# A change to a kernel

A Trainium2 kernel in raw Bass. Each change is traced through the code before it is run; then its result is given, and at the end why.

## The inputs

From the reference program:

~~~python
kernel_name = 'mk_xattn_ffn_d1_seqx_r2_d97cf2'
~~~

The reference program's inputs, by name, type and shape:

~~~text
x: float32 [8, 1024, 512]
ctx_1024: float32 [8, 2048, 512]
mask_BxS2_bf1: bool [8, 2048]
L0_xattn_Wq: float32 [512, 512]
L0_xattn_Wk: float32 [512, 512]
L0_xattn_Wv: float32 [512, 512]
L0_xattn_Wo: float32 [512, 512]
L0_xattn_bo: float32 [512]
L0_xattn_g1: float32 [512]
L0_xattn_b1: float32 [512]
L0_xattn_g2: float32 [512]
L0_xattn_b2: float32 [512]
L0_ffn_weight: float32 [512, 512]
L0_ffn_bias: float32 [512]
~~~

## The kernel

This version passes the check below. Parts that the changes do not touch are left out, as marked.

~~~python
from contextlib import ExitStack
import concourse.bass as bass
from concourse import mybir
F32, F16, F8, U8 = mybir.dt.float32, mybir.dt.float16, mybir.dt.float8e4, mybir.dt.uint8
ALU, ACT, AX = mybir.AluOpType, mybir.ActivationFunctionType, mybir.AxisListType
P = 128
def ds(start, n):
    return slice(start, start + n)
HALF = 512
EPS = 1e-5
MASK_K = MASK_Q = 60000.0
MAX_SCALE = 256.0
W_SCALE = 64.0
BLOCK = 32
FP6_MAX, SCALE_MIN = 7.5, 1e-30
FP8_STEP = 64.0
def apart(eng, mark):
    eng.sem_inc(mark, 1)
class Chain:
    def __init__(self, eng, sem, mark):
        self.eng, self.sem, self.mark, self.n = eng, sem, mark, 0
    def did(self, ins):
        ins.then_inc(self.sem, 1)
        self.n += 1
    def settle(self):
        self.eng.wait_ge(self.sem, self.n)
    def settle_apart(self):
        self.settle()
        apart(self.eng, self.mark)
def build(nc, x, ctx_in, mask, wqT, wkT, wvT, woT, bo, affine_in, w, wb, out):
    B, T, D = x.shape
    C = ctx_in.shape[1]
    H, HD = 16, D // 16
    CC = D // P
    G = H * HD // P
    J = P // HD
    assert (T, C, D, CC, G, J) == (1024, 2048, 512, 4, 4, 4)
    KT = C // P
    NU = 2 * G
    QT = HALF // P
    XCH, CCH = T // HALF, C // HALF
    NCH = XCH + CCH
    qk = lambda f: [("qk", f, i) for i in range(4)]
    vs = lambda f: [("v", f, i) for i in range(4)]
    FRONT = [p for f in range(NCH) for p in qk(f) + (vs(f) if XCH <= f < NCH - 2 else [])] + vs(NCH - 2) + vs(NCH - 1)
    PARTS = ((0, HD + 2, 2 * HD + 2), (2 * HD, 0, HD))
    MASK = (HD, 3 * HD)
    def piece(r, h):
        o, i = divmod(r, 4)
        return o // 2, 2 * (o % 2) + i // 2, 2 * h + i % 2
    HEAD = [(r, 0) for r in range(16)] + [(r, 1) for r in range(8, 16)]
    NHEAD = len(HEAD)
    DURING = dict(zip(FRONT[-18:], [2, 2] + [3, 3, 3, 3] + [3, 3, 2, 0] + [3, 3, 3, 3] + [3, 3, 3, 3]))
    TURN_AFTER = FRONT[-2]
    CALLS_FIRST = XCH
    NEXT_AT = (2, 6)
    CALLS = CCH + T // P + len(NEXT_AT)
    def call_x1(b, i):
        return b * CALLS + CALLS_FIRST + CCH + i + 1 + (sum(a < i for a in NEXT_AT) if b + 1 < B else 0)
    call_next = lambda b, i: call_x1(b, i) + 1
    turn_at = lambda f: 2 if f in (XCH - 1, XCH) else 1
    NB = D // BLOCK
    SCALE = float(HD) ** -0.5
    TT = T // P
    split_dram = nc.dram_tensor("weights_split", [P, 3 * CC * D], F32, kind="Internal").ap()
    wd_dram = nc.dram_tensor("ffn_weights_quantised", [P, CC * D], F32, kind="Internal").ap()
    levels = nc.dram_tensor("levels", [2, HALF], F16, kind="Internal").ap()
    mask_dram = nc.dram_tensor("mask_rows", [B, C], F16, kind="Internal").ap()
    nc.disable_value_cache = True
    with ExitStack() as es:
        sb = lambda name, shape, dt: es.enter_context(nc.sbuf_tensor(name, shape, dt))
        sem = lambda name: es.enter_context(nc.semaphore(name))
        KA = sb("keys_stacked", [P, H * C], F16)
        QA = sb("queries_stacked", [P, NU * J * HALF], F16)
        V = sb("values", [P, KT * D], F32)
        WO, WD = (sb(f"w{n}T", [P, CC, D], F32) for n in "od")
        W3 = sb("wkT_wvT_wqT", [P, 3 * CC * D], F32)
        split = lambda t: t.bitcast(F16).rearrange("p (s c d) -> p s c d", s=2, c=CC)
        WK, WV, WQ = (split(W3[:, CC * D * i:CC * D * i + CC * D]) for i in range(3))
        R = sb("region", [P, 8192], F32)
        T4 = [split(R[:, 2048 * i:2048 * i + 2048]) for i in range(2)]
        XB = [t.rearrange("p (n d) -> p n d", n=4) for t in (R[:, 4096:6144], V[:, 12 * D:16 * D])]
        KS = R[:, 6144:8192].bitcast(F16).rearrange("p (s g t) -> p s g t", s=2, g=G)
        PR = [R[:, 2048 * i:2048 * i + 2048] for i in range(4)]
        SUMS = [W3[:, J * HALF * i:J * HALF * (i + 1)] for i in range(3)] + \
            [sb("sums3", [P, J * HALF], F32)[:, :], WD[:, :, :].rearrange("p c d -> p (c d)")]
        AO = QA[:, :].bitcast(F32)
        AO_UNIT = J * HALF // 2
        X1 = R[:, 0:4096].rearrange("p (i d) -> p i d", i=TT)
        XD = [V[:, D * i:D * i + D] for i in range(2)]
        XDT = [V[:, D * (2 + i):D * (3 + i)].rearrange("p (c t) -> p c t", c=CC) for i in range(2)]
        RL = sb("row_sums_inverse", [P, HALF], F32)
        TF = [RL[:, :], sb("tokens_full", [P, HALF], F32)[:, :]]
        TF_FIRST = [V[:, D * i:D * i + D] for i in (6, 7)]
        Y8 = [RL[:, P * i:P * i + P].bitcast(F8) for i in range(2)]
        bo_all, wb_all = V[:, 4 * D:5 * D], V[:, 5 * D:6 * D]
        ident = sb("ident", [P, P], F32)
        ones = sb("ones", [P, HD], F32)
        zeros = sb("zeros", [HD, P], F16)
        spare = sb("spare", [P, 4], F32)
        affine = sb("affine", [P, 4, CC], F32)
        stats = sb("stats", [P, 4, 6], F32)
        mv = sb("mean_var", [P, 4, 2], F32)
# ... lines 104 to 115 left out
        PS = es.enter_context(nc.psum_tensor("banks", [P, 8, HALF], F32))
        MXB = [PS[:, 0:2, :], PS[:, 2:4, :]]
        bank = lambda c: PS[:, c, :]
        OB, LB = bank(6), bank(7)
        PJB = [OB, LB]
        TURN = PS[0:J * QT, 4, 0:P]
        def score_bank(tile, j):
            if tile < 8:
                return bank(4 + j % 2), 2
            slot = 4 * (tile - 8) + j + ((tile, j) >= (10, 2))
            return bank((7, 4, 5)[slot % 3]), 2 if tile == 10 and j >= 2 else 3
        def buffers(n):
            return [(0, 1, 2, 3, 4), (3, 1, 0, 2, 4), (2, 1, 3, 0, 4)][n % 3]
# ... lines 129 to 168 left out
        s_on = sem("unit_row_sums_copied")
        s_inv = sem("row_sums_inverted")
        s_an = sem("unit_normalised")
        s_xl = [sem(f"residual_loaded{i}") for i in range(2)]
        s_xb = sem("residual_biased")
# ... lines 174 to 189 left out
        def _(e):
            x_chunks = lambda b: x[ds(b, 1)].rearrange("a (c n p) d -> p (a c) n d", p=P, n=4)
            def tokens(c, src):
                e.dma_start(XB[c % 2], src).then_inc(s_x[c % 2], 16)
# ... lines 194 to 213 left out
            for par in range(2):
                for a in range(H // 2):
                    e.dma_start(KA[MASK[par] + 1:MASK[par] + 2, ds((2 * a + par) * C, C)]
                                .rearrange("p (o t) -> p o t", t=HALF),
                                levels[0:1].rearrange("a (o t) -> a o t", o=1)
                                .broadcast_to([1, C // HALF, HALF])).then_inc(s_mk, 16)
            def projection_weights():
                e.dma_start(W3[:, :], split_dram).then_inc(s_wr, 16)
            e.wait_ge(s_wd, 16)
            projection_weights()
            for b in range(0, B):
                xb = x_chunks(b)
                cb = ctx_in[ds(b, 1)].rearrange("a (c n p) d -> p (a c) n d", p=P, n=4)
                def stack(c):
                    parts = (0, 0, 1) if c >= XCH else (0, 1, 0)
                    for h in range(2):
                        gs = slice(2 * h, 2 * h + 2)
                        e.wait_ge(s_k2, (b * NCH + c) * G + 2 * h + 2)
                        for i, part in enumerate(parts):
                            for j in range(J):
                                rows = ds(PARTS[j % 2][i], HD)
                                k0 = (c - XCH) * HALF
                                dst = KAv[rows, gs, j, k0:k0 + HALF] if c >= XCH else QAv[rows, gs, c, j, :]
                                e.dma_start(dst, KS[HD * j:HD * j + HD, part, gs, :]).then_inc(s_kd[h], 16)
                KAv = KA[:, :].rearrange("p (g j t) -> p g j t", g=G, j=J)
                QAv = QA[:, :].rearrange("p (g q j t) -> p g q j t", g=G, q=2, j=J)
                for par in range(2):
                    e.dma_start(KA[MASK[par]:MASK[par] + 1, :].rearrange("p (a j t) -> p a j t", j=2, t=C)[:, :, par],
                                mask_dram[ds(b, 1), :].rearrange("b (o t) -> b o t", o=1)
                                .broadcast_to([1, H // 2, C])).then_inc(s_mk, 16)
                for par in range(2):
                    e.dma_start(QA[MASK[par]:MASK[par] + 1, :]
                                .rearrange("p (a j t) -> p a j t", j=2, t=HALF)[:, :, par],
                                levels[1:2].rearrange("a (o t) -> a o t", o=1)
                                .broadcast_to([1, NU * J // 2, HALF])).then_inc(s_mk, 16)
                for c in range(NCH):
                    if c + 2 < NCH:
                        e.wait_ge(s_tp, b * (CC * NCH) + CC * (c + 1))
                        tokens(c, cb[:, c + 2 - XCH])
                    stack(c)
                for g in range(0, NU // 2):
                    for q in range(2):
                        e.wait_ge(s_mc, b * NU + 2 * g + q + 1)
                        for par in range(2):
                            for a in range(2):
                                row = QA[MASK[par] + 1:MASK[par] + 2, ds(((2 * g + q) * J + 2 * a + par) * HALF, HALF)]
                                e.dma_start(row.rearrange("o (r p) -> o r p", p=P),
                                            mT[q][ds(8 * par + QT * a, QT), :]).then_inc(s_mr, 16)
                e.wait_ge(s_pv, b * (NU * KT) + (NU - 1) * KT + 6 + 4)
                for row, src in ((bo_all, bo), (wb_all, wb)):
                    e.dma_start(row, src.rearrange("(a n) -> a n", a=1).broadcast_to([P, D])).then_inc(s_xl[0], 16)
                e.wait_ge(s_pv, b * (NU * KT) + NU * KT + 4)
                e.dma_start(SUMS[4], wd_dram).then_inc(s_fl, 16)
                for h in range(2):
                    e.dma_start(X1[:, 4 * h:4 * h + 4, :], xb[:, h]).then_inc(s_xl[h], 16)
                if b + 1 < B:
                    for c in range(2):
                        tokens(c, x_chunks(b + 1)[:, c])
                    projection_weights()
                ob = out[ds(b, 1)].rearrange("a (i p) d -> p (a i) d", p=P)
                for i in range(TT):
                    e.wait_ge(s_y, b * TT + i + 1)
# ... lines 276 to 282 left out
        def _(e):
# ... lines 284 to 289 left out
            e.memset(zeros[:, P // 2:P], 0.0).then_inc(s_mxd, 2)
            for i, (s, n) in enumerate(((s_oc, 1), (s_on, 1), (s_an, 1), (s_out[1], 16))):
                e.memset(spare[:, i:i + 1], 0.0).then_inc(s, n)
            e.memset(mhalf[:, :], -0.5).then_inc(s_pr, 2)
# ... lines 294 to 300 left out
            e.tensor_scalar(R[0:B, 1024:1024 + C // 2].bitcast(F16), R[0:B, 2048:2048 + C], MASK_K, -MASK_K,
                            ALU.mult, ALU.add).then_inc(s_msk, 1)
            def rstd(count, var=ve, out=rs):
                e.wait_ge(s_ve, count)
                e.tensor_tensor(out[:, :], var[:, :], mhalf[:, 0:var.shape[1]], ALU.pow).then_inc(s_rs, 1)
            for c in range(CALLS_FIRST):
                rstd(c + 1)
            e.wait_ge(s_mdr, 32)
            for b in range(0, B):
                def low_tokens(b, c, full):
                    for cc in range(CC):
                        e.wait_ge(s_te, b * (CC * NCH) + (CC * c + cc + 1))
                        e.tensor_tensor(T4[c % 2][:, 1, cc, :], full[cc % 2], T4[c % 2][:, 0, cc, :],
                                        ALU.subtract).then_inc(s_tl, 1)
                if b == 0:
                    low_tokens(0, 0, TF_FIRST)
                for c in range(NCH):
                    if c > 0:
                        low_tokens(b, c, TF)
                    if XCH <= c + 1 < NCH:
                        rstd(b * CALLS + (CALLS_FIRST + c + 2 - XCH))
                for g in range(0, G):
                    for q in range(2):
                        n = b * NU + 2 * g + q
                        def pair(p, dst):
                            i = 2 * (p % 2)
                            for h in range(2):
                                half = ds(2 * HALF * h, 2 * HALF)
                                e.wait_ge(s_ex, n * (KT * J) + (2 * p + 1) * J + 2 * h + 4)
                                e.tensor_tensor(SUMS[dst][:, half], PR[i][:, half], PR[i + 1][:, half],
                                                ALU.add).then_inc(s_pr, 1)
                        first, one, two, three, second = buffers(2 * g + q)
                        end = g == G - 1 and q == 1
                        late = b * (2 * NU - 2) + 2 * (2 * g + q)
                        def merge(i, p, src):
                            e.wait_ge(s_pr, n * 14 + 2 + 2 * (p + 1))
                            if i > 0:
                                e.wait_ge(s_acc, (3 * n + i) * 16)
                            e.dma_start(SUMS[first], SUMS[src], accum_op=ALU.add).then_inc(s_acc, 16)
                        def merge_late(i, p, src):
                            e.wait_ge(s_pr, n * 14 + 2 + 2 * (p + 1))
                            if i > 0:
                                e.wait_ge(s_ac2, (late + i) * 16)
                            e.dma_start(SUMS[second], SUMS[src], accum_op=ALU.add).then_inc(s_ac2, 16)
                        e.wait_ge(s_pv, n * KT + 4)
                        if n > 0:
                            e.wait_ge(s_acc, 3 * n * 16)
                        pair(0, first)
                        if g + q > 0:
                            e.wait_ge(s_ac2, (late - 1) * 16)
                        pair(1, one)
                        merge(0, 1, one)
                        e.wait_ge(s_pv, n * KT + 4 + 3)
                        pair(2, two)
                        if g + q > 0:
                            e.wait_ge(s_ac2, late * 16)
                        pair(3, three)
                        merge(1, 2, two)
                        e.wait_ge(s_pv, n * KT + 4 + 6)
                        if g + q == 0:
                            e.wait_ge(s_fs, 16)
                            if b > 0:
                                e.wait_ge(s_ff, b * TT)
                        pair(4, second)
                        e.wait_ge(s_acc, (3 * n + 1) * 16)
                        pair(5, one)
                        merge(2, 3, three)
                        if not end:
                            merge_late(0, 5, one)
                        pair(6, two)
                        if not end:
                            merge_late(1, 6, two)
                e.wait_ge(s_xl[0], b * 48 + 48)
                def out_bias(i):
                    if i == 4:
                        e.wait_ge(s_xl[1], b * 16 + 16)
                    e.tensor_tensor(X1[:, i, :], X1[:, i, :], bo_all, ALU.add).then_inc(s_xb, 1)
                def x1_rstd(i):
                    var, out, shift = ve1[i % 2], rs1[i % 2], nb1[i % 2]
                    e.wait_ge(s_ve, call_x1(b, i))
                    if i >= 2:
                        e.wait_ge(s_nz, b * TT + i - 1)
                    e.tensor_tensor(out[:, :], var[:, :], mhalf[:, 0:1], ALU.pow).then_inc(s_rn, 1)
                    e.wait_ge(s_rn, b * TT + i + 1)
                    e.tensor_scalar(shift[:, :], mv1[i % 2][:, 0:1], out[:, :], -1.0,
                                    ALU.mult, ALU.mult).then_inc(s_rs, 1)
                def full_size(i):
                    e.wait_ge(s_qd, b * TT + i + 1)
                    e.tensor_tensor(XD[i % 2].rearrange("p (k e) -> p k e", e=BLOCK),
                                    Y8[i % 2].rearrange("p (k e) -> p k e", e=BLOCK),
                                    scale64[i % 2][:, :].rearrange("p (k o) -> p k o", o=1)
                                    .broadcast_to([P, NB, BLOCK]), ALU.mult).then_inc(s_xd, 1)
                out_bias(0)
                out_bias(1)
                for i in range(TT + 1):
                    if i > 0:
                        full_size(i - 1)
                    if i < TT:
                        x1_rstd(i)
                    if i > 0:
                        e.tensor_tensor(X1[:, i - 1, :], X1[:, i - 1, :], wb_all, ALU.add).then_inc(s_fb, 1)
                    if i + 2 < TT:
                        out_bias(i + 2)
# ... lines 404 to 408 left out
        def _(e):
            ch = Chain(e, s_dve, s_aparts[2])
            def norm_stats(tiles, stats, mean_var, var, twice=False):
# ... lines 412 to 419 left out
                if twice:
                    e.tensor_scalar(var, mean_var[:, :, 1], 1 + EPS, EPS * EPS, ALU.mult, ALU.add).then_inc(s_ve, 1)
                else:
                    e.tensor_scalar(var, mean_var[:, :, 1], EPS, None, ALU.add).then_inc(s_ve, 1)
            def centre(dst, src, mean, rstd):
                return e.tensor_scalar(dst, src, mean, rstd, ALU.subtract, ALU.mult)
            def norm(c, b, call):
                tiles = [XB[c % 2][:, i, :] for i in range(4)]
                twice = c < XCH
                e.wait_ge(s_x[c % 2], b * (8 * NCH) + c // 2 * 16 + 16)
                yield from norm_stats(tiles, stats, mv, ve[:, :], twice)
                yield
                e.wait_ge(s_rs, call)
                for i in range(4):
                    ins = centre(tiles[i], tiles[i], mv[:, i, 0:1], rs[:, i:i + 1])
                    if twice and i == 1:
                        yield
                ins.then_inc(s_nx, 1)
            def fp6_small(t, y8, scale):
# ... lines 439 to 441 left out
                ch.settle()
                ch.did(e.tensor_scalar(qscale[:, :], amax[:, :], 1.0 / FP6_MAX, SCALE_MIN, ALU.mult, ALU.max))
                ch.settle()
                ch.did(e.reciprocal(inv64[:, :], qscale[:, :]))
                ch.did(e.tensor_scalar(scale[:, :], qscale[:, :], FP8_STEP, None, ALU.mult))
                ch.settle()
                ch.did(e.tensor_scalar(inv64[:, :], inv64[:, :], 1.0 / FP8_STEP, None, ALU.mult))
                ch.settle_apart()
                return e.tensor_tensor(yb, tb, inv64[:, :].rearrange("p (k o) -> p k o", o=1)
                                       .broadcast_to([P, NB, BLOCK]), ALU.mult, saturate=False)
            def fp6(t):
                ch.did(fp6_small(t, Y8[0], scale64[0]))
                ch.settle_apart()
                tb, yb = (v.rearrange("p (k e) -> p k e", e=BLOCK) for v in (t, Y8[0]))
                return e.tensor_tensor(tb, yb, scale64[0][:, :].rearrange("p (k o) -> p k o", o=1)
                                       .broadcast_to([P, NB, BLOCK]), ALU.mult)
            e.wait_ge(s_wf, 48)
            for i in range(3):
                e.wait_ge(s_wh, i + 1)
                vi = split(V[:, CC * D * i:CC * D * (i + 1)])
                e.scalar_tensor_tensor(vi[:, 1, :, :].rearrange("p c d -> p (c d)"), W3[:, CC * D * i:CC * D * (i + 1)],
                                       W_SCALE, vi[:, 0, :, :].rearrange("p c d -> p (c d)"),
                                       ALU.mult, ALU.subtract).then_inc(s_wl, 1)
            e.wait_ge(s_w, 16 * 4)
            for n in range(4):
                fp6(XB[0][:, n, :]).then_inc(s_xd, 1)
            def queries_tokens(b, calls):
                yield from norm(0, b, calls[0])
                yield
                yield from norm(1, b, calls[1])
            for _ in queries_tokens(0, (1, 2)):
                pass
            for b in range(B):
                def low_part(f, i):
                    j = FRONT.index(("qk", f, i))
                    e.wait_ge(s_k1, b * (NCH * G) + G * f + i + 1)
                    e.scalar_tensor_tensor(KS[:, 1, i, :], PJB[j % 2], 1.0 / W_SCALE, KS[:, 0, i, :],
                                           ALU.mult, ALU.subtract).then_inc(s_k2, 1)
                NH = 2 * J * QT * NU
                def reduce_half(idx, parity, buf, r, h):
                    e.wait_ge(s_mxf, b * NH + idx + 1)
                    a, t, c = piece(r, h)
                    e.tensor_reduce(mpart[:, buf, :, a, t, c], MXB[parity], AX.X, ALU.max).then_inc(s_mxd, 1)
                def max_row(idx, buf, r):
                    for h in range(2):
                        reduce_half(idx + h, h, buf, r, h)
                def maxima(buf, n, reduced):
                    e.wait_ge(s_mxd, b * NH + reduced + 2)
                    e.tensor_reduce(nmax[:, buf, :], mpart[:, buf].rearrange("p j a t c -> p (j a t) c"), AX.X, ALU.max, negate=True).then_inc(s_nm, 1)
                def unit(g, q, last):
                    n = 2 * g + q
                    idx = 2 * NHEAD + 32 * n
                    m = b * NU + n
                    def invert(m, t):
                        if t == 0:
                            e.wait_ge(s_on, m + 2)
                        part = RL[:, t * P:t * P + P]
                        inv = e.reciprocal(part, part)
                        if t == QT - 1:
                            inv.then_inc(s_inv, 1)
                    def normalise(m, n):
                        e.wait_ge(s_inv, m + 1)
                        ao = AO[:, ds(n * AO_UNIT, HALF)]
                        e.tensor_tensor(ao, ao, RL[:, :], ALU.mult).then_inc(s_an, 1)
                    end = last and q == 1
                    if not end:
                        for t in range(QT):
                            max_row(idx + 8 + 2 * t, 1 - q, QT + t)
                        maxima(1 - q, n + 1, idx + 16)
                    if last:
                        for t in range(QT):
                            invert(m - 1, t)
                        normalise(m - 1, n - 1)
                    if not last:
                        for t in range(QT):
                            max_row(idx + 16 + 2 * t, q, 2 * QT + t)
                        for t in range(QT):
                            max_row(idx + 24 + 2 * t, q, 3 * QT + t)
                            if n > 0 and t >= 2:
                                invert(m - 1, t - 2)
                        for t in range(QT):
                            max_row(idx + 32 + 2 * t, q, t)
                            if n > 0 and t < 2:
                                invert(m - 1, t + 2)
                            if n > 0 and t == 1:
                                normalise(m - 1, n - 1)
                    if end:
                        for t in range(QT):
                            invert(m, t)
                        normalise(m, n)
                done = 0
                for j, (p, f, i) in enumerate(FRONT):
                    if j > 0 and FRONT[j - 1][0] == "qk":
                        low_part(*FRONT[j - 1][1:])
                    if p == "qk" and i == 0:
                        parts = iter(())
                        if XCH <= f + 1 < NCH:
                            parts = norm(f + 1, b, b * CALLS + (CALLS_FIRST + f + 2 - XCH))
                        if turn_at(f) == 1:
                            next(parts, None)
                    if p == "qk":
                        next(parts, None)
                    for _ in range(DURING.get((p, f, i), 0)):
                        r, u = HEAD[done % NHEAD]
                        reduce_half(done, done % 2, u, r, done // NHEAD)
                        done += 1
                        if done == NHEAD + 16:
                            maxima(0, 0, NHEAD + 16)
                for t in range(QT):
                    max_row(2 * NHEAD + 2 * t, 1, t)
                for g in range(0, G - 1):
                    unit(g, 0, False)
                    unit(g, 1, False)
                unit(G - 1, 0, True)
                unit(G - 1, 1, True)
                parts = queries_tokens(b + 1, [call_next(b, i) for i in NEXT_AT]) if b + 1 < B else iter(())
                def x1_tile(i):
                    e.wait_ge(s_op, b * TT + i + 1)
                    e.wait_ge(s_xb, b * TT + i + 1)
                    e.tensor_tensor(X1[:, i, :], bank(i % 2), X1[:, i, :], ALU.add).then_inc(s_x1, 1)
                    e.wait_ge(s_x1, b * TT + i + 1)
                    if i >= 2:
                        e.wait_ge(s_rs, call_x1(b, i - 2))
                        e.wait_ge(s_nz, b * TT + i - 1)
                    for _ in norm_stats([X1[:, i, :]], stats1, mv1[i % 2][:, :].rearrange("p (i s) -> p i s", i=1),
                                        ve1[i % 2][:, :]):
                        pass
                def quantise(i):
                    e.wait_ge(s_nz, b * TT + i + 1)
                    if i >= 2:
                        e.wait_ge(s_xd, 4 + b * TT + i - 1)
                    fp6_small(XD[i % 2], Y8[i % 2], scale64[i % 2]).then_inc(s_qd, 1)
                def y_tile(i):
                    e.wait_ge(s_ff, b * TT + i + 1)
                    e.wait_ge(s_fb, b * TT + i + 1)
                    e.tensor_tensor(X1[:, i, :], bank(4 + i % 2), X1[:, i, :], ALU.add).then_inc(s_y, 1)
                for i in range(TT + 3):
# ... lines 579 to 584 left out
                    if i >= 1:
                        next(parts, None)
        @blk.scalar
        def _(e):
# ... lines 589 to 598 left out
            for b in range(0, B):
                def turned(b, c, buf, x_side, ccs=range(CC), full=TF, first_bank=4):
                    for cc in ccs:
                        k = CC * c + cc
                        e.wait_ge(s_tp, b * (CC * NCH) + k + 1)
                        if k >= 2:
                            e.wait_ge(s_tl, b * (CC * NCH) + k - 1)
                        for dst, done in ((full[cc % 2], s_tf), (T4[buf][:, 0, cc, :], s_te)):
                            e.activation(dst, bank(first_bank + cc % 2), ACT.Identity,
                                         bias=affine[:, 2 * x_side + 1, cc:cc + 1],
                                         scale=affine[:, 2 * x_side, cc:cc + 1]).then_inc(done, 1)
                def high_part(f, i, j):
                    if f > 0 and i % 2 == 0:
                        e.wait_ge(s_kd[i // 2], (b * NCH + f) * (16 * 3 * J))
                    e.wait_ge(s_pj, b * len(FRONT) + j + 1)
                    e.activation(KS[:, 0, i, :], PJB[j % 2], ACT.Copy, scale=1.0 / W_SCALE).then_inc(s_k1, 1)
                def value(f, i, j):
                    e.wait_ge(s_pj, b * len(FRONT) + j + 1)
                    e.activation(V[:, ds((4 * (f - XCH) + i) * D, D)], PJB[j % 2], ACT.Copy,
                                 scale=1.0 / W_SCALE).then_inc(s_vv, 1)
                def exps(m, g, k, u, halfway=None):
                    kt = 4 * k + u
                    e.wait_ge(s_pv, m * KT + kt + (2 if kt in (2, 3) else 1))
# ... lines 622 to 631 left out
                def turned_maxima(n, buf):
                    e.wait_ge(s_mt, b * NU + n + 1)
                    e.activation(mT[buf][:, :], TURN, ACT.Copy, scale=1.0 / MAX_SCALE).then_inc(s_mc, 1)
                def unit(g, q, last):
                    n = 2 * g + q
                    m = b * NU + n
                    end = last and q == 1
                    ng = g + q
                    def row_sums(m, steps):
                        e.wait_ge(s_an, m + 1)
                        e.wait_ge(s_pv, m * KT + 4 + steps)
                        e.activation(RL[:, :], LB, ACT.Copy).then_inc(s_on, 1)
                    def turned():
                        e.wait_ge(s_mr, 64 * (m + 1))
                        turned_maxima(n + 1, 1 - q)
                    for k in range(0, KT // 4 - 1):
                        for u in range(4):
                            kt = 4 * k + u + 1
                            halfway = None
                            if kt == 7 and n > 0:
                                halfway = lambda: row_sums(m - 1, KT + 6)
# ... lines 653 to 657 left out
                    def outputs():
                        e.wait_ge(s_po, m + 1)
                        e.activation(AO[:, ds(n * AO_UNIT, HALF)], OB, ACT.Copy).then_inc(s_oc, 1)
                    if not end:
                        exps(m + 1, ng, 0, 0, outputs)
# ... lines 663 to 665 left out
                if b == 0:
                    turned(0, 0, 0, 1, range(CC), TF_FIRST, 6)
                for j, (p, f, i) in enumerate(FRONT):
                    if p == "qk":
                        high_part(f, i, j)
# ... lines 671 to 676 left out
                    if (p, f, i) == TURN_AFTER:
                        turned_maxima(0, 0)
                exps(b * NU, 0, 0, 0)
                for g in range(0, G - 1):
                    unit(g, 0, False)
# ... lines 682 to 685 left out
                    if i >= 2:
                        k = i - 2
                        e.wait_ge(s_tt, 4 + b * TT + k + 1)
                        if k >= 2:
                            e.wait_ge(s_ff, b * TT + k - 1)
                        e.activation(XDT[k % 2], bank(2 + k % 2).rearrange("p (c t) -> p c t", c=CC),
                                     ACT.Copy).then_inc(s_tc, 1)
                    if i < TT:
                        e.wait_ge(s_rs, call_x1(b, i))
                        e.activation(XD[i % 2], X1[:, i, :], ACT.Identity, bias=nb1[i % 2][:, :],
                                     scale=rs1[i % 2][:, :]).then_inc(s_nz, 1)
                    if i == TT:
                        e.wait_ge(s_out[0], b * 64 + 64)
                    if i >= TT and b + 1 < B:
                        turned(b + 1, 0, 0, 1, range(2 * (i - TT), 2 * (i - TT) + 2), TF_FIRST, 6)
                apart(e, s_aparts[1])
        @blk.tensor
        def _(e):
            def turn(dst, src):
                for i in range(4):
                    mm = e.transpose(dst[:, i * P:i * P + P], src(i), ident[:, :])
                return mm
            e.wait_ge(s_id, 2)
            for n in range(4):
                e.wait_ge(s_xd, n + 1)
                if n >= 2:
                    e.wait_ge(s_tc, n - 1)
                turn(bank(n % 2), lambda c: XB[0][:, n, c * P:c * P + P]).then_inc(s_tt, 1)
            e.wait_ge(s_tc, 4)
            e.wait_ge(s_w, 16 * 4)
            for b in range(0, B):
                def turn_chunk(b, c, first_bank=4):
                    e.wait_ge(s_nx, b * NCH + c + 1)
                    if c == 1 and b > 0:
                        e.wait_ge(s_y, b * TT)
                    for cc in range(CC):
                        k = CC * c + cc
                        if k >= 2:
                            e.wait_ge(s_te, b * (CC * NCH) + k - 1)
                        turn(bank(first_bank + cc % 2), lambda i: XB[c % 2][:, i, cc * P:cc * P + P]).then_inc(s_tp, 1)
                        yield
                def contract(bank, lhs, rhs):
                    for cc in range(CC):
                        mm = e.matmul(bank, lhs(cc), rhs(cc), start=(cc == 0), stop=(cc == CC - 1))
                    return mm
                def contract_split(bank, lhs, rhs, beside, turning):
                    for cc in range(CC):
                        for i, (p, r) in enumerate(((0, 0), (0, 1), (1, 0))):
                            mm = e.matmul(bank, lhs(p, cc), rhs(r, cc), start=(cc == 0 and i == 0),
                                          stop=(cc == CC - 1 and i == 2))
                        if cc < CC - 1:
                            next(beside, None)
                        if cc % 2 == 0:
                            next(turning, None)
                    return mm
                def front():
                    if b == 0:
                        for _ in turn_chunk(0, 0, 6):
                            pass
                    e.wait_ge(s_wr, b * 16 + 16)
                    done = 0
                    def head(first, n):
                        for d in range(first, first + n):
                            if d in (0, NHEAD):
                                c = XCH + CCH // 2 if d == 0 else NCH
                                e.wait_ge(s_kd[0], (b * NCH + c) * (16 * 3 * J))
                            if d == 0:
                                e.wait_ge(s_mk, 16 * H + b * 64 + 64)
                            r, u = HEAD[d % NHEAD]
                            e.wait_ge(s_mxd, b * NH + (d + 1))
                            max_pair(d % 2, 0, u, r, d // NHEAD)
                            yield
                    for j, (p, f, i) in enumerate(FRONT):
                        if p == "qk" and i == 0:
                            e.wait_ge(s_tl, b * (CC * NCH) + CC * (f + 1))
                        if j >= 2:
                            p2, f2, i2 = FRONT[j - 2]
                            if p2 == "qk":
                                e.wait_ge(s_k2, b * (NCH * G) + G * f2 + i2 + 1)
                            else:
                                e.wait_ge(s_vv, b * KT + 4 * (f2 - XCH) + i2 + 1)
                        tok = T4[f % 2]
                        if p == "qk" and i == turn_at(f) and f + 1 < NCH:
                            turns = turn_chunk(b, f + 1)
                        turning = turns if p == "qk" and i - turn_at(f) in (0, 1) and f + 1 < NCH else iter(())
                        beside = head(done, DURING.get((p, f, i), 0))
                        done += DURING.get((p, f, i), 0)
                        if p == "qk":
                            W = WK if f >= XCH else WQ
                            contract_split(PJB[j % 2], lambda s, cc: W[:, s, cc, i * P:i * P + P],
                                           lambda s, cc: tok[:, s, cc, :], beside, turning).then_inc(s_pj, 1)
                        else:
                            contract_split(PJB[j % 2], lambda s, cc: tok[:, s, cc, i * P:i * P + P],
                                           lambda s, cc: WV[:, s, cc, :], beside, turning).then_inc(s_pj, 1)
                        if (p, f, i) == TURN_AFTER:
                            turn_maxima(b * NU, 0)
                NH = 2 * J * QT * NU
                STR = 3 * HD + 2
                def max_pair(parity, g, q, r, h):
                    a, t, c = piece(r, h)
                    for i in range(2):
                        rows = ds(2 * HD * i, HD + 1)
                        mm = e.matmul(MXB[parity][:, i, :],
                                      QA[rows, ds(((2 * g + q) * J + 2 * a + i) * HALF + t * P, P)],
                                      KA[rows, ds((g * J + 2 * a + i) * C + c * HALF, HALF)], start=True, stop=True)
                    mm.then_inc(s_mxf, 1)
                def turn_maxima(m, buf):
                    e.wait_ge(s_nm, m + 1)
                    e.matmul(TURN, nmax[:, buf, :], ident[:, :], start=True, stop=True).then_inc(s_mt, 1)
                def step(m, ex, ka, qa, v, u, tile, row=None, after=None, sums=(), end=False, between=None, scores=True,
                         weigh=True, fresh=None, closing=False, turning=True):
                    if row:
                        count, *piece_of = row
                    if after:
                        e.wait_ge(*after)
                    def score(j):
                        if scores:
                            dst, back = score_bank(tile, j)
                            e.wait_ge(s_ex, ex + (u + 1) * J + j + 3 - back)
                            if tile == 8 and j == 0:
                                e.wait_ge(s_on, m + 1)
                            if tile == 11 and j == 0 and turning:
                                e.wait_ge(s_mc, m + 2)
                            e.matmul(dst, KA[0:STR, ds(ka + (j * C + (u + 1) * P), P)],
                                     QA[0:STR, ds(qa[j], HALF)], start=True, stop=True).then_inc(s_st, 1)
                    def max_part(h):
                        e.wait_ge(s_mxd, count + (h + 1))
                        max_pair(h, *piece_of, h)
                    def outputs():
                        e.wait_ge(s_ex, ex + (u * J + J + 2))
                        for j in range(J):
                            mm = e.matmul(OB[HD * j:HD * j + HD, :], V[:, ds(v + u * D + HD * j, HD)],
                                          PR[u][:, j * HALF:j * HALF + HALF], start=False, stop=end,
                                          skip_group_check=True)
                        return mm
# ... lines 821 to 837 left out
                    for i, (src, ready) in enumerate(sums):
                        if ready:
                            e.wait_ge(*ready)
                        for j in range(J):
                            mm = e.matmul(LB[HD * j:HD * j + HD, :], ones[:, :], src[:, ds(j * HALF, HALF)],
                                          start=False, stop=closing and i == len(sums) - 1, skip_group_check=True)
                    mm.then_inc(s_pv, 1)
                def clear(bank, left, count):
                    e.wait_ge(left, count)
                    e.matmul(bank[:, 0:2], zeros[:, :], zeros[:, 0:2], start=True, stop=False,
                             skip_group_check=True)
                def unit(g, q, last):
                    m = (b * NU + 2 * g + q)
                    end = last and q == 1
                    ng, nq = (g, 1) if q == 0 else (g + 1, 0)
                    K3 = KT // 4 - 1
                    qa = [(2 * g + q) * (J * HALF) + j * HALF for j in range(J)]
                    def at(k, head, to, tq, made):
                        ex = (m * (KT * J) + k * (4 * J))
                        ka = g * (J * C) + k * (4 * P)
                        if not made:
                            return ex, ka, k * (4 * D) + g * P, [None] * QT
                        count = (b * NH + (2 * g + q) * (2 * J * QT) + k * 8 + 2 * NHEAD)
                        return ex, ka, k * (4 * D) + g * P, [(count + 2 * t, to, tq, 4 * head + t) for t in range(QT)]
                    def turn_next(ex):
                        e.wait_ge(s_ex, ex + (2 * J + 2))
                        turn_maxima(m + 1, 1 - q)
                    def quad(k, ex, ka, v, rows):
                        for u in range(4):
                            t = 4 * k + u
                            sums = []
                            if g + q > 0:
                                if t == 0:
                                    sums = [(PR[3], None)]
                                if t == 2:
                                    sums = [(SUMS[buffers(2 * g + q - 1)[0]], (s_acc, 48 * m))]
                                if t == 5:
                                    sums = [(SUMS[4], (s_ac2, 16 * (b * (2 * NU - 2) + 2 * (2 * g + q))))]
                            step(m, ex, ka, qa, v, u, t + 1, rows[u], sums=sums, closing=t == 5,
                                 between=(lambda: turn_next(ex)) if t == 9 and not end else None, turning=not end)
                    clear(OB, s_oc, m + 1)
                    quad(0, *at(0, 0, ng, nq, not end))
# ... lines 880 to 885 left out
                    if end:
                        first, one, two, three, second = (SUMS[i] for i in buffers(2 * g + q))
                        left = [(PR[3], None), (second, (s_pr, m * 14 + 12)), (one, (s_pr, m * 14 + 14)),
                                (two, (s_pr, m * 14 + 16)), (first, (s_acc, 48 * (m + 1)))]
                    nqa = None if end else [((2 * ng + nq) * (J * HALF) + j * HALF) for j in range(J)]
                    step(m, ex, ng * (J * C) - 4 * P, nqa, v, 3, 0, rows[3], None if end else (s_mr, 64 * (m + 2)),
                         [(PR[2], None)] + left, True, scores=not end, closing=end,
                         fresh=(s_ex, ex + (4 * J + 2)))
                front()
                e.wait_ge(s_kd[1], (b * NCH + NCH) * (16 * 3 * J))
                e.wait_ge(s_mr, 64 * (b * NU) + 64)
                e.wait_ge(s_vv, b * KT + KT)
                step(b * NU, b * (NU * KT * J) - J, -P, [j * HALF for j in range(J)], 0, 0, 0, weigh=False)
                for g in range(0, G - 1):
                    unit(g, 0, False)
# ... lines 901 to 904 left out
                for i in range(TT + 2):
                    if i % 4 == 0 and i < TT:
                        e.wait_ge(s_an, b * NU + NU + i // 4)
                    if i < TT:
                        if i >= 2:
                            e.wait_ge(s_x1, b * TT + i - 1)
                        contract(bank(i % 2), lambda cc: AO[:, ds((2 * cc + i // 4) * AO_UNIT + i % 4 * P, P)],
                                 lambda cc: WO[:, cc, :]).then_inc(s_op, 1)
                    if i >= 2:
                        k = i - 2
# ... lines 915 to 918 left out
                        if i >= TT:
                            next(first_turns, None)
                            next(first_turns, None)
                        e.wait_ge(s_tc, 4 + b * TT + k + 1)
                        if k >= 2:
                            e.wait_ge(s_y, b * TT + k - 1)
                        if k == 0:
                            e.wait_ge(s_fl, b * 16 + 16)
                        contract(bank(4 + k % 2), lambda cc: XDT[k % 2][:, cc, :],
                                 lambda cc: WD[:, cc, :]).then_inc(s_ff, 1)
                next(first_turns, None)
                if b + 1 == B:
                    e.wait_ge(s_y, b * TT + TT)
def kernel(x, ctx_1024, mask_BxS2_bf1, L0_xattn_Wq, L0_xattn_Wk, L0_xattn_Wv, L0_xattn_Wo, L0_xattn_bo,
# ... lines 933 to 946 left out
    aps = [nc.dram_tensor(f"in_{k}", a.shape, mybir.dt.from_np(a.dtype), kind="ExternalInput").ap()
           for k, a in ins.items()]
    y = nc.dram_tensor("out", ins["x"].shape, F32, kind="ExternalOutput").ap()
# ... lines 950 to 953 left out
~~~

## The check

Each version is built for the chip and then run in the instruction-level simulator with its race detector on. The run must end, and the outputs must be finite and agree with the reference within bounds. A version can fail by a data race, a semaphore race, a deadlock, NaN or inf, wrong values, a read of memory that it has not written, or a refusal by the build. The simulator fills memory that was never written with NaN and refuses most reads of bytes that still belong to an earlier tile.

## Change 1, to the kernel above

~~~diff
--- before.py
+++ after.py
@@ -50,7 +50,7 @@
         return o // 2, 2 * (o % 2) + i // 2, 2 * h + i % 2
     HEAD = [(r, 0) for r in range(16)] + [(r, 1) for r in range(8, 16)]
     NHEAD = len(HEAD)
-    DURING = dict(zip(FRONT[-18:], [2, 2] + [3, 3, 3, 3] + [3, 3, 2, 0] + [3, 3, 3, 3] + [3, 3, 3, 3]))
+    DURING = dict(zip(FRONT[-16:], [3, 3, 3, 3] + [3, 3, 3, 3] + [0, 3, 3, 3] + [4, 4, 4, 3]))
     TURN_AFTER = FRONT[-2]
     CALLS_FIRST = XCH
     NEXT_AT = (2, 6)
@@ -350,6 +350,10 @@
                             e.wait_ge(s_ac2, (late - 1) * 16)
                         pair(1, one)
                         merge(0, 1, one)
+                        if 2 <= 2 * g + q < NU - 1:
+                            e.wait_ge(s_inv, n - 1)
+                            ao = AO[:, ds((2 * g + q - 2) * AO_UNIT, HALF)]
+                            e.tensor_tensor(ao, ao, RL[:, :], ALU.mult).then_inc(s_an, 1)
                         e.wait_ge(s_pv, n * KT + 4 + 3)
                         pair(2, two)
                         if g + q > 0:
@@ -523,8 +527,6 @@
                             max_row(idx + 32 + 2 * t, q, t)
                             if n > 0 and t < 2:
                                 invert(m - 1, t + 2)
-                            if n > 0 and t == 1:
-                                normalise(m - 1, n - 1)
                     if end:
                         for t in range(QT):
                             invert(m, t)
~~~

### Trace

1. Hunks in order.
 - `DURING`: keyed on `FRONT[-16:]` instead of `FRONT[-18:]`, with new counts ending `[4, 4, 4, 3]`. It sets how many max pairs the tensor queue issues beside each projection and how many `reduce_half` calls the vector queue makes (`MXB`, `s_mxf`, `s_mxd`, `s_kd`).
 - Gpsimd queue: for local units 2..6, a wait on `s_inv`, then an in-place multiply of `AO` by `RL`, incrementing `s_an`.
 - Vector `unit`: removes `normalise(m - 1, n - 1)` at t == 1, with its wait on `s_inv`.

2. Which units are normalised? The removed call ran for n = 1..5, covering 0..4. The new one runs for 2g+q = 2..6 and covers u-2 = 0..4. Units 5, 6 and 7 remain on vector under `last` and `end`. Each is covered exactly once.

3. Is the gpsimd wait value right? `normalise(m)` waits `s_inv >= m + 1`; with m = n-2 that is n-1, as written. The last `invert` quarter increments `s_inv` after the earlier quarters in the vector queue, and its chain began at `e.wait_ge(s_on, m + 2)`, which follows the scalar copy of that unit's `AO` in the scalar queue. ScalarE and VectorE are strict FIFO. Both operands are SBUF F32, legal on GpSimd.

4. Can `s_an` be met by the wrong engine's increment? `row_sums` of unit 5 waits `s_an >= 6`: one initial plus norms 0..4. Only then do `s_on`, `invert` and vector's `normalise` of unit 5 follow, so gpsimd's increment for unit 4 precedes vector's. `RL` is rewritten only behind that same wait. The projection reads wait `b * NU + NU + i // 4` at i = 0 and i = 4, counting the same totals. Closed for the next batch too, since gpsimd's first wait there is s_inv >= 9.

5. Does the new wait stall the pipeline? `invert(m - 1, 3)` runs after `max_row(idx + 32 + 2, ...)`, made at t = 1 of the following unit's quad 0. Gpsimd reaches its wait after pair(1), needing tiles up to 3; `row_sums` comes at kt == 7. The printed order contains no cycle here. Parts of `exps` and `step` are left out and do not enter this.

6. `DURING` sum. With XCH = 2 and NCH = 6, `FRONT` ends qk4, qk5, v4, v5: sixteen entries. Old: 4 + 12 + 8 + 12 + 12 = 48. New: 12 + 12 + 9 + 15 = 48 = 2·NHEAD. d = 24 begins at v4[1], after every part of qk5, so the key wait at `d in (0, NHEAD)` can be met; d = 0 begins at qk4[0], later than before.

7. Can one projection carry four pairs? `head` yields after every `max_pair`, so one `next` issues one pair. In `contract_split` the call is `if cc < CC - 1: next(beside, None)`; CC = 4 gives cc = 0, 1, 2, three calls. Nothing in `front` drains `beside` afterwards, yet `done += DURING.get(...)` adds 4. The fourth pair is never issued. The old maximum was 3.

8. Tensor numbers for b = 0. Before v5[0], done = 33, with d = 0..32 issued. v5[0] issues 33, 34, 35 and drops 36. v5[1] starts at 37, issues 37, 38, 39 and drops 40. v5[2] starts at 41. The number issued before it is 39, so `s_mxf` can reach only 39.

9. Vector numbers. `reduce_half(idx)` waits `s_mxf >= idx + 1` for every idx. With 36 issued, idx 0..35 finish and `s_mxd` = 2 + 36 = 38. d = 37 waits `s_mxd >= 38`: passes. idx 36 then sees 37 and reads stale `MXB[0]`, holding d = 34. d = 38 waits 39 and d = 39 waits 40, both met. idx 37 and 38 complete, giving `s_mxd` = 41. idx 39 waits `s_mxf >= 40`.

10. The tensor queue at d = 41 waits `s_mxd >= 42`, one above 41. Vector needs `s_mxf` 40, one above 39. Each is the other's only source. The initial 2 comes from `.then_inc(s_mxd, 2)` and agrees with d = 1 waiting 2 and d = 2 needing the first reduction.

11. Does a race show before that? idx 36 reads `MXB[0]` after d = 34 finished, and d = 38 waits for idx 36's increment. d = 39 waits for idx 37 before writing `MXB[1]`. The accesses stay ordered; the stale maximum is finite and never reaches an output.

12. Weighing: the moved normalisation is ordered by `s_inv` and `s_an`. The fours in `DURING` lose pairs on every schedule, and the forecast is a mutual wait between the tensor and vector queues in v5[2] of the first batch.

Verdict before the run: it deadlocks (chance of passing: 2 in 100).

### Result

The version deadlocked.

~~~text
DeadlockException: Deadlock detected!
simulate(): machine quiescent with 59 timeline(s) still parked — deadlock:
  core 0 I-14000: parked on SemWait { wait: SyncWait { sync_type: semaphore, id: 122, ant_name: Some("projected"), wait_mode: sem_ge_imm, wait_value: Some(39), wait_reg: None }, receive_overhead_ns: 8 }
  core 0 I-2049: parked on SemWait { wait: SyncWait { sync_type: semaphore, id: 135, ant_name: Some("exponentials_made"), wait_mode: sem_ge_imm, wait_value: Some(8), wait_reg: None }, receive_overhead_ns: 35 }
  core 0 I-258: parked on SemWait { wait: SyncWait { sync_type: semaphore, id: 132, ant_name: Some("maxima_copied"), wait_mode: sem_ge_imm, wait_value: Some(1), wait_reg: None }, receive_overhead_ns: 0 }
  core 0 I-27009: parked on SemWait { wait: SyncWait { sync_type: semaphore, id: 129, ant_name: Some("max_scores_reduced"), wait_mode: sem_ge_imm, wait_value: Some(42), wait_reg: None }, receive_overhead_ns: 29 }
[cut]
~~~

## Trying a fix

Steps 7 to 10 found it. "max_scores_reduced" 42 is the tensor queue's d = 41; "projected" 39 is scalar waiting for FRONT[38], v5[2]. The vector's `s_mxf` wait is not in the cut message. `contract_split` must drain `beside`, which keeps the new fours and the empty v4[0].

~~~diff
--- before.py
+++ after.py
@@ -738,4 +738,7 @@
                         if cc < CC - 1:
                             next(beside, None)
+                        if cc == CC - 2:
+                            for _ in beside:
+                                pass
                         if cc % 2 == 0:
                             next(turning, None)
~~~

After its third call, each projection issues whatever pairs remain, before its last group of matmuls, so 48 pairs meet 48 reductions. The fourth pair waits only for the reduction two back, which the vector queue makes without any later projection. Reduction 39 falls in v5[1], so `maxima` precedes `turn_maxima` after v5[2]. The remaining risk is the gpsimd normalisation, first exercised now; its `s_inv` and `s_an` order appears closed. Chance of passing: 88 in 100.

The patched version passed the check.

The pass bears out the cause and, in the simulator, the moved normalisation that the deadlock had kept from running; the patched version was not run on a chip. Draining `beside` cures the fault and keeps the planned counts. It gives up only the spacing of the fourth pair, which now follows the third directly. The table is another place to mend, not tried here: sixteen threes also make 48, but fill the empty v4[0].

## Why change 1 failed

The rule comes from the code: `head` yields after each `max_pair`, so a projection issues only as many pairs as the consumer takes from it, while `done` advances by the planned count. Before the change no `DURING` entry exceeded the three calls.

A chip would hang too (not run): the Trainium skill's "Debugging Trainium Hangs" page names unsatisfiable semaphore waits as a cause, and these counts do not depend on timing.

The trace in hindsight. The trace's verdict of a deadlock was right. Step 7 decided it by setting three `next` calls against an entry of 4, and steps 8 to 10 carried the loss to the printed wait; these steps hold when recounted. Step 3's order of the `AO` copy before `row_sums` rests partly on `exps`, most of whose body is left out. Step 5 goes too far in saying that the left-out parts of `exps` and `step` do not enter: no printed line calls `max_part` or `halfway`, and where they are called decides when the max pairs and the row sums come. The patched version keeps the moved normalisation, so its pass in the simulator supports steps 2 to 5 on the wait values and the absence of a cycle there; it settles nothing about the chip.

To carry over. When a table of work counts feeding a generator is changed, compare its largest entry with how often the consumer calls `next` per item, and check whether the running index advances by the planned or the issued count.
